# A change to a kernel

A Trainium2 kernel in raw Bass. Each change is traced through the code before it is run; then its result is given, and at the end why.

## The inputs

The reference program's inputs, by name, type and shape:

~~~text
x: float32 [8, 256, 128]
ctx_1024: float32 [8, 256, 128]
mask_B_ik0: int32 [8]
mask_BxS2_bk0: bool [8, 256]
L0_attn_q_w: float32 [128, 128]
L0_attn_k_w: float32 [128, 128]
L0_attn_v_w: float32 [128, 128]
L0_attn_o_w: float32 [128, 128]
L0_attn_q_b: float32 [128]
L0_attn_k_b: float32 [128]
L0_attn_v_b: float32 [128]
L0_attn_o_b: float32 [128]
L0_attn_ln_q_g: float32 [128]
L0_attn_ln_q_b: float32 [128]
L0_attn_ln_k_g: float32 [128]
L0_attn_ln_k_b: float32 [128]
L0_attn_ln_v_g: float32 [128]
L0_attn_ln_v_b: float32 [128]
L0_attn_beta_param: float32 [16]
L0_xattn_wq: float32 [128, 128]
L0_xattn_bq: float32 [128]
L0_xattn_wk: float32 [128, 128]
L0_xattn_bk: float32 [128]
L0_xattn_wv: float32 [128, 128]
L0_xattn_bv: float32 [128]
L0_xattn_wo: float32 [128, 128]
L0_xattn_bo: float32 [128]
L0_xattn_pos_bias: float32 [256, 256]
L0_xattn_gamma: float32 [128]
L0_xattn_beta: float32 [128]
L0_xattn_w1: float32 [128, 512]
L0_xattn_b1: float32 [512]
L0_xattn_w2: float32 [512, 128]
L0_xattn_b2: float32 [128]
L0_ffn_router_w: float32 [8, 128]
L0_ffn_rg: float32 [8, 128, 512]
L0_ffn_ru: float32 [8, 128, 512]
L0_ffn_rd: float32 [8, 512, 128]
L0_ffn_sg: float32 [128, 1024]
L0_ffn_su: float32 [128, 1024]
L0_ffn_sd: float32 [1024, 128]
L1_attn_q_w: float32 [128, 128]
L1_attn_k_w: float32 [128, 128]
L1_attn_v_w: float32 [128, 128]
L1_attn_conv_q_w: float32 [128, 4]
L1_attn_conv_k_w: float32 [128, 4]
L1_attn_conv_v_w: float32 [128, 4]
L1_attn_b_w: float32 [128, 8]
L1_attn_mix_w: float32 [128, 8]
L1_attn_mix_b: float32 [8]
L1_attn_mix_bias: float32 [8]
L1_attn_o_norm_w: float32 [16]
L1_attn_o_w: float32 [128, 128]
L1_xattn_w_q: float32 [1024, 128]
L1_xattn_b_q: float32 [1024]
L1_xattn_w_k: float32 [1024, 128]
L1_xattn_b_k: float32 [1024]
L1_xattn_w_v: float32 [1024, 128]
L1_xattn_b_v: float32 [1024]
L1_xattn_w_o: float32 [128, 1024]
L1_xattn_b_o: float32 [128]
L1_ffn_gate_w: float32 [8, 128]
L1_ffn_gate_b: float32 [8]
L1_ffn_w1: float32 [8, 128, 256]
L1_ffn_b1: float32 [8, 256]
L1_ffn_w2: float32 [8, 256, 128]
L1_ffn_b2: float32 [8, 128]
L2_attn_slope_rate: float32 [8, 1, 1]
L2_attn_qkvu_w: float32 [512, 128]
L2_attn_qkvu_b: float32 [512]
L2_attn_out_w: float32 [128, 128]
L2_attn_out_b: float32 [128]
L2_attn_theta: float32 [8, 1, 16]
L2_xattn_rms_scale: float32 [128]
L2_xattn_q_w: float32 [4, 128, 32]
L2_xattn_kv_w: float32 [2, 1, 128, 32]
L2_xattn_out_w: float32 [4, 32, 128]
L2_ffn_clip_x: float32 [1]
L2_ffn_clip_down: float32 [1]
L2_ffn_w_gate: float32 [352, 128]
L2_ffn_w_up: float32 [352, 128]
L2_ffn_w_down: float32 [128, 352]
L3_attn_Wq: float32 [128, 128]
L3_attn_bq: float32 [128]
L3_attn_Wk: float32 [128, 128]
L3_attn_bk: float32 [128]
L3_attn_Wv: float32 [128, 128]
L3_attn_bv: float32 [128]
L3_attn_Wo: float32 [128, 128]
L3_attn_bo: float32 [128]
L3_xattn_Wq: float32 [128, 128]
L3_xattn_bq: float32 [128]
L3_xattn_Wk: float32 [128, 128]
L3_xattn_bk: float32 [128]
L3_xattn_Wv: float32 [128, 128]
L3_xattn_bv: float32 [128]
L3_xattn_Wo: float32 [128, 128]
L3_xattn_bo: float32 [128]
L3_ffn_in_proj_w: float32 [384, 128]
L3_ffn_in_proj_b: float32 [384]
L3_ffn_out_proj_w: float32 [128, 128]
L3_ffn_out_proj_b: float32 [128]
L3_ffn_ln1_g: float32 [128]
L3_ffn_ln1_b: float32 [128]
L3_ffn_ln2_g: float32 [128]
L3_ffn_ln2_b: float32 [128]
L3_ffn_wg: float32 [128, 8]
L3_ffn_w1: float32 [8, 128, 512]
L3_ffn_b1: float32 [8, 512]
L3_ffn_w2: float32 [8, 512, 128]
L3_ffn_b2: float32 [8, 128]
~~~

## The kernel

This version passes the check below. Parts that the changes do not touch are left out, as marked.

~~~python
import numpy as np
import concourse.bass as bass
from concourse import mybir
F32 = mybir.dt.float32
BF16 = mybir.dt.bfloat16
I32 = mybir.dt.int32
U8 = mybir.dt.uint8
ACT = mybir.ActivationFunctionType
ALU = mybir.AluOpType
AX = mybir.AxisListType
P = 128
B, S = 8, 256
N = B * S
CH = 512
# ... lines 15 to 19 left out
        self.sem = nc.alloc_semaphore(name)
        self.base = 0
    def at(self, n):
        return self.base + n
    def advance(self, n):
        self.base += n
class Chain:
    def __init__(self, eng, sem):
        self.eng, self.sem, self.n = eng, sem, 0
    def link(self, ins):
        self.n += 1
        ins.then_inc(self.sem, 1)
        self.eng.wait_ge(self.sem, self.n)
    def step(self, ins):
        self.n += 1
        ins.then_inc(self.sem, 1)
# ... lines 36 to 38 left out
    def clear(self):
        if self.n:
            self.eng.wait_ge(self.sem, self.n)
            self.eng.sem_clear(self.sem)
            self.n = 0
class Core:
# ... lines 45 to 52 left out
    def __init__(self, nc, slots, packs):
        self.nc, self.slots, self.packs = nc, slots, packs
        self.sig = {n: Signal(nc, n) for n in self.SIGNALS}
        self.vector_chain = nc.alloc_semaphore("vector_chain")
        self.scalar_chain = nc.alloc_semaphore("scalar_chain")
        self.pool_chain = nc.alloc_semaphore("pool_chain")
        self.psum = nc.alloc_psum_tensor("psum", [P, 8, CH], F32)
        self.X = nc.alloc_sbuf_tensor("residual", [P, N], F32)
        self.CT = nc.alloc_sbuf_tensor("context", [P, N], F32)
        self.HN = nc.alloc_sbuf_tensor("normed_input", [P, N], F32)
        self.T = nc.alloc_sbuf_tensor("tiles", [P, 4, N], F32)
# ... lines 64 to 71 left out
    def w(self, name):
        pack, off, shape = self.slots[name]
        t = self.small if pack == "small" else self.big
        n = int(np.prod(shape[1:]))
        off += self.pack_base[pack] if pack != "small" else 0
        return shaped(t[:, off:off + n], shape[1:])
# ... lines 78 to 87 left out
        self.core, self.off = core, 0
    def take(self, *dims):
        n = int(np.prod(dims))
        a = self.core.work[:, self.off:self.off + n]
        self.off += n
        assert self.off <= self.core.work_words, (self.off, self.core.work_words)
        return shaped(a, dims)
# ... lines 95 to 101 left out
    for sig, _, _ in loads:
        sig.advance(16)
def pack_load(c, sig, pack, lo=0, hi=None):
# ... lines 105 to 113 left out
def norm_stage(c, src, dst, eps, centre=True, gain=None, shift=None):
    nc = c.nc
    a = Arena(c)
    sq, std, inv = a.take(N), a.take(CH), a.take(CH)
# ... lines 118 to 233 left out
def attention_stage(c, H, dh, q_src, k_src, v_src, wq, bq, wk, bk, wv, bv, wo, bo, scale=1.0,
# ... lines 235 to 241 left out
    NG = H // 2
    vg = P // (2 * dh)
    vw = dh if shared_kv else P
    U = 4
# ... lines 246 to 252 left out
    VR = {1: 8, 2: 4}.get(vg, 2)
# ... lines 254 to 256 left out
    qb, kb = a.take(2, S), a.take(2, S)
    vsb = a.take(2, S)
    vb = a.take(VR, 2, nvh * ve)
    probs = None if skip_max else a.take(2, U, S)
    raw = a.take(2, U, S) if (mask or top) else None
    rest = a.take(2, U, S) if top else None
    turned = a.take(2, 2, 2, S)
# ... lines 264 to 270 left out
    ident = c.w("identity")
    def bank(i):
        return c.psum[:, i, :]
    def pair(g):
        return c.psum[:, 2 * (g % 2):2 * (g % 2) + 2, :]
# ... lines 276 to 304 left out
    def engine(eng, step, chain=None):
# ... lines 306 to 316 left out
    with nc.Block() as block:
        @block.gpsimd
        def _(pool):
            def step(it, t, ok):
                if t < W and t % NG == 0:
                    if ok(t - 2 * NG):
                        pool.wait_ge(c.v_ready.sem, after(c.v_ready, "v", it, val_n(t - NG) - 1))
                    nc.gpsimd.tensor_copy(vsb[:, (t // NG) % 2], v_src[:, bass.ds(seq_of(it, t) * S, S)]) \
                        .then_inc(c.staged.sem, 1)
                g = t - 1
                if top and ok(g):
                    pool.wait_ge(c.probs_ready.sem, after(c.probs_ready, "g", it, g))
                    nc.gpsimd.tensor_tensor(probs[:, g % 2], probs[:, g % 2], rest[:, g % 2], ALU.subtract) \
                        .then_inc(c.probs_picked.sem, 1)
# ... lines 331 to 436 left out
        def _(act):
            def step(it, t, ok):
                g = t
                if g < W and starts_tile(g):
                    i = g % NG // gpt
                    for n, (dst, b, src) in enumerate(((kb, bk, 6), (qb, bq, 7))):
                        act.wait_ge(c.qk_ready.sem, c.qk_ready.base + it * 2 * per["q"] + 2 * tile_n(g) + n + 1)
                        nc.scalar.activation(dst[:, tile_n(g) % 2, :], bank(src)[:, 0:S], ACT.Identity,
                                             bias=0.0 if b is None else b[:, i:i + 1]).then_inc(c.qk_taken.sem, 1)
# ... lines 446 to 461 left out
                if ok(g) and skip_max:
# ... lines 463 to 465 left out
                    for head in range(2):
                        h = g % NG * 2 + head
                        ins = nc.scalar.activation(turned[:, g % 2, head].rearrange("p t s -> p (t s)"),
                                                   pair(g)[:, head, :], ACT.Exp, scale=head_scale[:, h:h + 1])
                    ins.then_inc(c.probs_ready.sem, 1)
                elif ok(g):
# ... lines 472 to 474 left out
                    for u in range(U):
                        src = raw[:, g % 2, u, :] if mask else scores(g)[:, u, :]
                        ins = nc.scalar.activation(probs[:, g % 2, u, :], src, ACT.Exp,
                                                   bias=nbias[:, g % 2, u:u + 1], scale=scale,
                                                   accum_out=sums[:, g % 4, u:u + 1])
                        if top:
                            ins = nc.scalar.activation(rest[:, g % 2, u, :], raw[:, g % 2, u, :], ACT.Exp,
                                                       bias=nbias[:, g % 2, u:u + 1], scale=scale,
# ... lines 483 to 486 left out
        def _(dve):
            chain = Chain(dve, c.vector_chain)
            def maxima(it, g):
# ... lines 490 to 507 left out
                if mask:
                    for u in range(U):
                        ins = nc.vector.tensor_tensor_reduce(raw[:, s, u, :], scores(g)[:, u, :],
# ... lines 511 to 517 left out
            def step(it, t, ok):
# ... lines 519 to 525 left out
                if g < W and starts_values(g):
# ... lines 527 to 529 left out
                    if bv is None:
                        ins = nc.vector.tensor_copy(dst, src)
                    else:
                        lo = g % NG // vg * P
                        b = bv[:, lo:lo + vw].rearrange("p (h e) -> p h e", e=dh).unsqueeze(1)
                        ins = nc.vector.tensor_tensor(dst, src, b.broadcast_to([P, 2, nvh, dh]), ALU.add)
                    ins.then_inc(c.v_taken.sem, 1)
                k = t - TURN
                if ok(k) and not skip_max:
# ... lines 539 to 545 left out
                    if not top:
                        dve.wait_ge(c.probs_turned.sem, c.probs_turned.base + it * 2 * W + 2 * k + 2)
                        if ok(k - 2):
                            dve.wait_ge(c.mixed_ready.sem, after(c.mixed_ready, "g", it, k - 2))
                        nc.vector.tensor_copy(turned[:, k % 2, 1].rearrange("p t s -> p (t s)"), bank(5)) \
                            .then_inc(c.turned_copied.sem, 1)
                m = t - MIX
                if ok(m):
                    dve.wait_ge(c.mixed_ready.sem, after(c.mixed_ready, "g", it, m))
# ... lines 555 to 558 left out
                    inv = rsum[:, m % 4, :].rearrange("p (h q) -> p h q", q=2).unsqueeze(3)
                    nc.vector.tensor_tensor(dst, mixed.rearrange("p (h q) d -> p h q d", q=2)[:, :, :, 0:dh],
                                            inv.broadcast_to([P, 2, 2, dh]), ALU.mult) \
                        .then_inc(c.mixed_taken.sem, 1)
                o = t - OUT
                if ok(o) and ends_output(o):
                    dve.wait_ge(c.out_product.sem, after(c.out_product, "o", it, out_n(o)))
                    xs = c.X[:, bass.ds(seq_of(it, o) * S, S)]
                    bias = 0.0 if bo is None or o % NG >= vg else bo
# ... lines 568 to 570 left out
            if n_p:
                dve.wait_ge(c.aux_p.sem, c.aux_p.at(n_p))
# ... lines 573 to 583 left out
def l2_stage(c, tensors):
    nc = c.nc
    a = Arena(c)
    sq, norm, inv = a.take(len(tensors), N), a.take(len(tensors), CH), a.take(len(tensors), CH)
# ... lines 588 to 592 left out
    with nc.Block() as block:
        @block.scalar
        def _(act):
            for t, i in steps:
                nc.scalar.activation(sq[:, t, ch[i]], tensors[t][:, ch[i]], ACT.Square).then_inc(c.aux_s.sem, 1)
            for t in range(len(tensors)):
                act.wait_ge(c.aux_pe.sem, c.aux_pe.at(t + 1))
                nc.scalar.activation(norm[:, t, :], c.psum[:, t, :], ACT.Sqrt).then_inc(c.aux_s2.sem, 1)
        @block.tensor
        def _(pe):
# ... lines 603 to 608 left out
            for n, (t, i) in enumerate(steps):
                if i == 0:
                    pe.wait_ge(c.aux_v.sem, c.aux_v.at(t + 1))
                if n >= 4:
                    pe.wait_ge(c.aux_v2.sem, c.aux_v2.at(n - 3))
                nc.tensor.matmul(c.psum[:, 4 + n % 4, :], avg[group[i], :], inv[group[i], t, :], start=True,
                                 stop=True, tile_position=(i * G, 0)).then_inc(c.aux_pe2.sem, 1)
        @block.vector
        def _(dve):
            chain = Chain(dve, c.vector_chain)
            for t in range(len(tensors)):
                dve.wait_ge(c.aux_s2.sem, c.aux_s2.at(t + 1))
                chain.link(nc.vector.tensor_scalar(norm[:, t, :], norm[:, t, :], 1e-6, None, ALU.max))
                nc.vector.reciprocal(inv[:, t, :], norm[:, t, :]).then_inc(c.aux_v.sem, 1)
            for n, (t, i) in enumerate(steps):
                dve.wait_ge(c.aux_pe2.sem, c.aux_pe2.at(n + 1))
                nc.vector.scalar_tensor_tensor(tensors[t][:, ch[i]], tensors[t][:, ch[i]], float(P // G),
                                               c.psum[:, 4 + n % 4, :], ALU.mult, ALU.mult).then_inc(c.aux_v2.sem, 1)
            chain.clear()
    for s, n in ((c.aux_s, len(steps)), (c.aux_s2, len(tensors)), (c.aux_pe, len(tensors)), (c.aux_pe2, len(steps)),
                 (c.aux_v, len(tensors)), (c.aux_v2, len(steps))):
        s.advance(n)
def layer0_attention(c):
# ... lines 632 to 644 left out
    with nc.Block() as block:
        @block.scalar
        def _(act):
            chain = Chain(act, c.scalar_chain)
            chain.link(nc.scalar.activation(c.work[:, 0:16], beta, ACT.Abs))
            chain.link(nc.scalar.activation(c.work[:, 16:32], c.work[:, 0:16], ACT.Exp, scale=-1.0))
            nc.scalar.activation(c.work[:, 32:48], c.work[:, 16:32], ACT.Ln, bias=c.w("one")).then_inc(c.aux_s.sem, 1)
            act.wait_ge(c.aux_s.sem, c.aux_s.at(1))
            chain.clear()
        @block.vector
        def _(dve):
# ... lines 656 to 661 left out
            chain.clear()
    c.aux_s.advance(1)
    pad = c.w("pad8")
    attention_stage(c, 16, 8, c.T[:, 3, :], qn, vn, [pad[:, t, :] for t in range(4)], None,
                    [pad[:, t, :] for t in range(4)], None, c.w("L0a_wv"), c.w("L0a_bv"), [c.w("L0a_wo")],
                    c.w("L0a_bo"), head_scale=beta, skip_max=True, residual2=c.HN)
def add_stage(c, dst, one, other):
    nc = c.nc
    lo, hi = slice(0, N * 5 // 8), slice(N * 5 // 8, N)
    with nc.Block() as block:
        @block.vector
        def _(dve):
            nc.vector.tensor_tensor(dst[:, lo], one[:, lo], other[:, lo], ALU.add)
# ... lines 675 to 680 stand in the diff
    emb = c.T[:, 3, :]
    add_stage(c, emb, c.HN, c.CT)
    sq, k, v = c.T[:, 0, :], c.T[:, 1, :], c.T[:, 2, :]
    project_stage(c, [([emb], [c.w("L0x_wq")], c.w("L0x_bq"), ACT.Sigmoid, sq, None),
                      ([emb], [c.w("L0x_wk")], c.w("L0x_bk"), None, k, None),
                      ([emb], [c.w("L0x_wv")], c.w("L0x_bv"), None, v, None)])
# ... lines 687 to 697 stand in the diff
            chain = Chain(dve, c.vector_chain)
            chain.link(nc.vector.tensor_tensor(w, c.w("L0x_pos"), c.w("L0x_band"), ALU.mult))
            chain.link(nc.vector.reduce_max(wmax, w, AX.X))
            nc.vector.tensor_scalar(nwmax, wmax, -1.0, None, ALU.mult).then_inc(c.aux_v.sem, 1)
            for t in range(2):
                dve.wait_ge(c.aux_pe.sem, c.aux_pe.at(2 * t + 2))
# ... lines 704 to 738 stand in the diff
            for j in range(2):
# ... lines 740 to 757 stand in the diff
    project_stage(c, [([sq], [c.w("L0x_wo")], c.w("L0x_bo"), None, k, emb)])
    norm_stage(c, k, c.HN, "eps5", gain=c.w("L0x_gamma"), shift=c.w("L0x_beta"))
    w1, b1, w2 = c.w("L0x_w1"), c.w("L0x_b1"), c.w("L0x_w2")
    hidden = [c.T[:, t, :] for t in range(4)]
    project_stage(c, [([c.HN], [w1[:, t * P:(t + 1) * P]], b1[:, t:t + 1], ACT.Relu, hidden[t], None)
                      for t in range(4)])
    project_stage(c, [(hidden, [w2[:, t, :] for t in range(4)], c.w("L0x_b2"), None, c.HN, c.HN)])
    norm_stage(c, c.HN, c.HN, "eps5", gain=c.w("L0x_gamma"), shift=c.w("L0x_beta"))
    add_stage(c, c.X, c.X, c.HN)
E = 8
NT = N // P
def route_stage(c, src, router, bias, w_t, a, mode, capacity=None):
    nc = c.nc
    ident = c.w("identity")
    logits, p, t1, t2, first, second, weight, chosen = [a.take(NT, E) for _ in range(8)]
    before = a.take(NT, E)
    m, r = a.take(NT), a.take(NT)
    falling = c.w("falling").unsqueeze(1).broadcast_to([P, NT, E])
    ps = c.psum[:, 0, 0:NT * E].rearrange("p (t e) -> p t e", e=E)
    def over(x):
        return x.unsqueeze(2).broadcast_to([P, NT, E])
    with nc.Block() as block:
        @block.tensor
        def _(pe):
# ... lines 782 to 784 left out
            if capacity is not None:
                pe.wait_ge(c.aux_v2.sem, c.aux_v2.at(1))
                flat = chosen.rearrange("p t e -> p (t e)")
                nc.tensor.matmul(c.psum[:, 1, 0:P], c.w("upper"), flat, start=True, stop=True)
                nc.tensor.matmul(c.psum[:, 2, 0:P], c.w("ones"), flat, start=True, stop=True) \
                    .then_inc(c.aux_pe2.sem, 1)
            pe.wait_ge(c.aux_v3.sem, c.aux_v3.at(1))
            for t in range(NT):
                mm = nc.tensor.transpose(c.psum[0:E, 4 + t // 4, (t % 4) * P:(t % 4 + 1) * P], weight[:, t, :], ident)
            mm.then_inc(c.aux_pe3.sem, 1)
        @block.gpsimd
        def _(pool):
            nc.gpsimd.memset(w_t, 0.0).then_inc(c.aux_p.sem, 1)
        @block.scalar
        def _(act):
            act.wait_ge(c.aux_v.sem, c.aux_v.at(1))
            nc.scalar.activation(p, t1, ACT.Exp).then_inc(c.aux_s.sem, 1)
            act.wait_ge(c.aux_p.sem, c.aux_p.at(1))
            act.wait_ge(c.aux_pe3.sem, c.aux_pe3.at(1))
            for i in range(NC):
                nc.scalar.copy(w_t[0:E, i * CH:(i + 1) * CH], c.psum[0:E, 4 + i, :])
        @block.vector
        def _(dve):
# ... lines 808 to 810 left out
            if bias is None:
                ch.link(v.tensor_copy(logits, ps))
            else:
                ch.link(v.tensor_tensor(logits, ps, bias.unsqueeze(1).broadcast_to([P, NT, E]), ALU.add))
            ch.link(v.reduce_max(m, logits, AX.X))
            v.tensor_tensor(t1, logits, over(m), ALU.subtract).then_inc(c.aux_v.sem, 1)
            dve.wait_ge(c.aux_s.sem, c.aux_s.at(1))
            ch.link(v.reduce_sum(m, p, AX.X))
            ch.link(v.reciprocal(r, m))
            ch.link(v.tensor_tensor(p, p, over(r), ALU.mult))
            def likeliest(q, one_hot):
                ch.link(v.reduce_max(m, q, AX.X))
                ch.link(v.tensor_tensor(t1, q, over(m), ALU.is_equal))
                ch.link(v.tensor_tensor(t1, t1, falling, ALU.mult))
                ch.link(v.reduce_max(m, t1, AX.X))
                ch.link(v.tensor_tensor(one_hot, t1, over(m), ALU.is_equal))
# ... lines 827 to 838 left out
            if capacity is not None:
                v.memset(before[:, 0, :], 0.0).then_inc(c.aux_v2.sem, 1)
                dve.wait_ge(c.aux_pe2.sem, c.aux_pe2.at(1))
# ... lines 842 to 847 left out
                v.tensor_tensor(weight, weight, t1, ALU.mult).then_inc(c.aux_v3.sem, 1)
            else:
                v.memset(before[:, 0, :], 0.0).then_inc(c.aux_v3.sem, 1)
            dve.wait_ge(c.aux_v3.sem, c.aux_v3.at(1))
# ... lines 852 to 857 left out
def expert_stage(c, src, experts, w_t, a, out_bias=None):
# ... lines 859 to 876 left out
    with nc.Block() as block:
        @block.tensor
        def _(pe):
            with pe.Fori(0, NC) as i:
                x = src[:, bass.ds(i * CH, CH)]
                u0, e0, r0 = i * NU, i * NE, i * NR
                for n in range(NU + LAG):
                    if n < NU:
                        e, t = units[n]
                        if t == 0 and experts[e][0] is not None:
                            r = routed.index(e)
                            pe.wait_ge(c.aux_s2.sem, c.aux_s2.base + r0 + r)
                            nc.tensor.matmul(c.psum[:, 6, :], pick[:, experts[e][0], :],
                                             w_t[:, bass.ds(i * CH, CH)], start=True, stop=True) \
                                .then_inc(c.aux_pe3.sem, 1)
                        depth = 2 if gated else 4
# ... lines 893 to 931 left out
        def _(dve):
            chain = Chain(dve, c.vector_chain)
            with dve.Fori(0, NC) as i:
                u0, e0, r0 = i * NU, i * NE, i * NR
                def take(e):
                    dve.wait_ge(c.aux_pe2.sem, c.aux_pe2.base + u0 + (e + 1) * per_expert)
                    if experts[e][0] is None:
                        src_ = c.psum[:, 4 + e % 2, :]
                    else:
                        r = routed.index(e)
                        dve.wait_ge(c.aux_s2.sem, c.aux_s2.base + r0 + r + 1)
                        src_ = part[:, e % 2, :]
                        chain.link(nc.vector.tensor_tensor(src_, c.psum[:, 4 + e % 2, :], wb[:, r % 2, :], ALU.mult))
                    if e == 0:
                        ins = nc.vector.tensor_copy(acc, src_)
                    else:
                        ins = nc.vector.tensor_tensor(acc, acc, src_, ALU.add)
                    ins.then_inc(c.aux_v2.sem, 1)
                    dve.wait_ge(c.aux_v2.sem, c.aux_v2.base + e0 + e + 1)
                for n in range(NU):
# ... lines 952 to 954 left out
                    if gated:
                        dve.wait_ge(c.aux_s.sem, c.aux_s.base + u0 + n + 1)
                        dve.wait_ge(c.aux_pe.sem, c.aux_pe.base + 2 * (u0 + n) + 2)
                        ins = nc.vector.tensor_tensor(hid[:, n % 4, :], act_buf[:, n % 2, :],
                                                      c.psum[:, gate_bank(n) + 1, :], ALU.mult)
                    else:
                        dve.wait_ge(c.aux_pe.sem, c.aux_pe.base + u0 + n + 1)
                        ins = nc.vector.tensor_scalar(hid[:, n % 4, :], c.psum[:, gate_bank(n), :],
# ... lines 963 to 997 left out
def turn_stage(c, groups):
    nc = c.nc
    ident = c.w("identity")
    def bank(n, k):
        return c.psum[:, n % 8, 0:k * P].rearrange("p (k x) -> p k x", x=P)
    with nc.Block() as block:
        @block.tensor
        def _(pe):
            for n, (views, _) in enumerate(groups):
                if n >= 8:
                    sig = c.product_taken if n % 2 == 0 else c.product_taken_v
# ... lines 1009 to 1027 left out
def conv_stage(c, tensors, taps):
# ... lines 1029 to 1031 left out
    with nc.Block() as block:
        @block.vector
        def _(dve):
            chain = Chain(dve, c.vector_chain)
            for x, w, y in zip(tensors, taps, acc):
# ... lines 1037 to 1040 left out
                for back in range(1, K):
                    ins = nc.vector.scalar_tensor_tensor(ys[:, :, back:], xs[:, :, 0:S - back],
# ... lines 1043 to 1055 left out
def layer1_attention(c):
    nc = c.nc
    H, D = 8, 16
    first = c.slots["causal"][1]
# ... lines 1060 to 1068 left out
    qt, kt, vbt, _, vt = [a.take(2, B, P) for _ in range(5)]
    gates, gsum = a.take(NT, 2 * H), a.take(NT, H)
    lengths, inv = a.take(2, 2 * B * H), a.take(2, 2 * B * H)
    mark = a.off
    GT = 16
# ... lines 1074 to 1077 left out
    for src, dst in ((q, qt), (k, kt), (v, vt)):
# ... lines 1079 to 1155 left out
        for src, dst in ((q2, q_r), (k2, k_r)):
# ... lines 1157 to 1161 left out
    C = 4
# ... lines 1163 to 1168 left out
        base = sum(NCH * (C - x) * D for x in range(1, back))
        return flat[:, base:base + NCH * (C - back) * D].rearrange("p (n i d) -> p n i d", i=C - back, d=D)
    def entries(first, n=1):
# ... lines 1172 to 1207 left out
    staged = c.T[:, 2, N - 4 * GT * D:].rearrange("p (n r t d) -> p n r t d", n=2, r=2, d=D)
# ... lines 1209 to 1399 left out
def layer2_attention(c):
    nc = c.nc
    H, D = 8, 16
# ... lines 1403 to 1417 left out
    vsb, vb = a.take(2, S), a.take(2, H, P)
# ... lines 1419 to 1422 left out
    qb, kb = qk[:, :, 0:2, :], qk[:, :, 2:4, :]
    en = a.take(4, 2 * S)
    LAG = 2
    with nc.Block() as block:
        @block.gpsimd
        def _(pool):
            nc.gpsimd.memset(vb, 0.0).then_inc(c.aux_v.sem, 1)
            with pool.Fori(0, B // 2) as i:
                for s in range(2):
# ... lines 1432 to 1434 left out
                    for t, (q, k) in enumerate(((q0, k0), (q1, k1))):
                        nc.gpsimd.tensor_tensor(qb[:, s, t, :], q[:, src], trig[:, t, :], ALU.mult)
                        ins = nc.gpsimd.tensor_tensor(kb[:, s, t, :], k[:, src], trig[:, t, :], ALU.mult)
# ... lines 1438 to 1473 left out
        def _(act):
            for h in range(H):
                ins = nc.scalar.activation(decay[:, h, :], c.w("L2a_lower").rearrange("p t s -> p (t s)"), ACT.Exp,
                                           scale=c.w("L2a_slope")[:, h:h + 1])
# ... lines 1478 to 1484 left out
        def _(dve):
            dve.wait_ge(c.aux_s.sem, c.aux_s.at(1))
            dve.wait_ge(c.aux_v.sem, c.aux_v.at(1))
            with dve.Fori(0, B // 2) as i:
                for s in range(2):
# ... lines 1490 to 1493 left out
                    for kt in range(2):
                        dst = vb[:, kt].rearrange("p h x -> p (h x)")
                        dst = bass.AP(tensor=dst.tensor, offset=dst.offset, ap=[dst.ap[0], [P + D, H], [1, D]])
                        ins = nc.vector.tensor_tensor(dst, c.psum[:, 7, kt * P:(kt + 1) * P]
# ... lines 1498 to 1520 left out
def layer2_cross(c):
# ... lines 1522 to 1530 left out
    for src, name, dst in ((c.HN, "q", c.T[:, 0, :]), (c.T[:, 3, :], "k", c.T[:, 1, :])):
# ... lines 1532 to 1561 left out
    ident = c.w("identity")
# ... lines 1563 to 1566 left out
def layer2_mlp(c):
    nc = c.nc
    I = 352
# ... lines 1570 to 1576 left out
    ident = a.take(P // 2).bitcast(BF16)
# ... lines 1578 to 1585 left out
    with nc.Block() as block:
# ... lines 1587 to 1596 left out
        def _(dve):
# ... lines 1598 to 1620 left out
            dve.wait_ge(c.aux_p.sem, c.aux_p.at(1))
# ... lines 1622 to 1633 left out
    turned = c.psum[:, 0:4, :].rearrange("p a x -> p (a x)").bitcast(BF16)
# ... lines 1635 to 1649 left out
    with nc.Block() as block:
# ... lines 1651 to 1660 left out
        def _(act):
            for n, (i, t) in enumerate(units):
# ... lines 1663 to 1665 left out
                nc.scalar.activation(part[0:rows[t], n % 2, :], c.psum[0:rows[t], 2 * (n % 4), :], ACT.Silu,
                                     scale=ws[0:rows[t], t:t + 1]).then_inc(c.aux_s.sem, 1)
        @block.vector
        def _(dve):
            for n, (i, t) in enumerate(units):
# ... lines 1671 to 1677 left out
    with nc.Block() as block:
        @block.vector
        def _(dve):
# ... lines 1681 to 1683 left out
            for t in range(3):
                ch.link(v.tensor_reduce(peak[0:rows[t], t:t + 1], hidden[t][0:rows[t], :], AX.X, ALU.max,
                                        apply_absolute_value=True))
            v.reduce_max(amax[:, 2:3], peak[:, 0:3], AX.X).then_inc(c.aux_v.sem, 1)
            dve.wait_ge(c.aux_p.sem, c.aux_p.at(1))
            ch.link(v.tensor_tensor(xs[:, 2:3], amax[:, 3:4], sigm[:, 1:2], ALU.mult))
            ch.link(v.tensor_scalar(xs[:, 3:4], xs[:, 2:3], float(1.0 / 127.0), None, ALU.mult))
            ch.link(v.reciprocal(xs[:, 2:3], xs[:, 3:4]))
            ch.link(v.tensor_scalar(ws[:, 7:8], ws[:, 6:7], xs[:, 3:4], None, ALU.mult))
            for t in range(3):
                h = hidden[t][0:rows[t], :]
                ch.link(v.tensor_scalar(h, h, xs[0:rows[t], 2:3], MAGIC, ALU.mult, ALU.add))
                ch.link(v.tensor_scalar(h, h, MAGIC, 127.0, ALU.subtract, ALU.min))
                ch.link(v.tensor_scalar(hq[t][0:rows[t], :], h, -128.0, None, ALU.max))
            ch.clear()
        @block.gpsimd
        def _(pool):
            pool.wait_ge(c.aux_v.sem, c.aux_v.at(1))
            nc.gpsimd.partition_all_reduce(amax[:, 3:4], amax[:, 2:3], P, bass.bass_isa.ReduceOp.max) \
                .then_inc(c.aux_p.sem, 1)
    c.aux_v.advance(1)
    c.aux_p.advance(1)
# ... lines 1706 to 1720 left out
def layer3_attention(c):
# ... lines 1722 to 1724 left out
    wq, wk = c.w("L3a_wq"), c.w("L3a_wk")
    attention_stage(c, 16, 8, c.HN, c.HN, c.HN, [wq[:, t, :] for t in range(4)], c.w("L3a_bq"),
                    [wk[:, t, :] for t in range(4)], c.w("L3a_bk"), c.w("L3a_wv"), c.w("L3a_bv"), [c.w("L3a_wo")],
                    c.w("L3a_bo"), scale=float(8 ** -0.5), top=32)
def layer3_cross(c):
    nc = c.nc
    H, D = 16, 8
    J = S // H
    norm_stage(c, c.X, c.HN, "eps5")
    q, k = c.T[:, 0, :], c.T[:, 1, :]
# ... lines 1735 to 1814 stand in the diff
        s.advance(B * n)
    project_stage(c, [([q], [c.w("L3x_wo")], c.w("L3x_bo"), None, c.X, c.X)])
def position_attention(c, q, k, v, out, scale):
    nc = c.nc
    a = Arena(c)
    prod, less, ex = a.take(2, N), a.take(2, N), a.take(2, N)
    weighted = a.take(N)
    m, total, inv, mix = a.take(2, S), a.take(S), a.take(S), a.take(S)
    def scores(s):
        return c.psum[:, 4 * s:4 * s + 4, :].rearrange("p a x -> p (a x)")
# ... lines 1825 to 1828 left out
    def run(eng, step, chain=None):
        step(0, 0, True, False)
        if chain is not None:
            chain.clear()
        with eng.Fori(0, (B - 2) // 2) as i:
            step(i * 2 + 1, 1, True, True)
            step(i * 2 + 2, 0, True, True)
            if chain is not None:
                chain.clear()
        step(B - 1, 1, False, True)
        step(B, 0, False, True)
        if chain is not None:
            chain.clear()
    is_last = lambda l: isinstance(l, int) and l == B
    with nc.Block() as block:
        @block.gpsimd
        def _(pool):
            def product(l, s):
                nc.gpsimd.tensor_tensor(grid(prod[:, s]), grid(k),
                                        q[:, bass.ds(l * S, S)].unsqueeze(1).broadcast_to([P, B, S]), ALU.mult) \
                    .then_inc(c.aux_p.sem, 1)
            def step(l, s, more, before):
                if more:
                    if before:
                        pool.wait_ge(c.aux_pe.sem, c.aux_pe.base + l)
                    product(l + 1, 1 - s)
                if before:
                    pool.wait_ge(c.aux_s.sem, c.aux_s.base + l)
                    pool.wait_ge(c.aux_v2.sem, c.aux_v2.base + l)
                    nc.gpsimd.tensor_tensor(weighted, ex[:, 1 - s], v, ALU.mult).then_inc(c.aux_p2.sem, 1)
            product(0, 0)
            run(pool, step)
        @block.tensor
        def _(pe):
            def step(l, s, more, before):
                if is_last(l):
                    return
                pe.wait_ge(c.aux_p.sem, c.aux_p.base + l + 1)
                if before:
                    pe.wait_ge(c.aux_v3.sem, c.aux_v3.base + l)
                for i in range(NC):
                    mm = nc.tensor.matmul(c.psum[:, 4 * s + i, :], c.w("L3f_heads"), prod[:, s, i * CH:(i + 1) * CH],
                                          start=True, stop=True)
                mm.then_inc(c.aux_pe.sem, 1)
            run(pe, step)
        @block.scalar
        def _(act):
            def step(l, s, more, before):
                if is_last(l):
                    return
                act.wait_ge(c.aux_v3.sem, c.aux_v3.base + l + 2)
                nc.scalar.activation(ex[:, s], less[:, s], ACT.Exp, scale=scale).then_inc(c.aux_s.sem, 1)
            run(act, step)
        @block.vector
        def _(dve):
            chain = Chain(dve, c.vector_chain)
            nc.vector.memset(m[:, 0], 0.0).then_inc(c.aux_v3.sem, 1)
            nc.vector.memset(m[:, 1], 0.0).then_inc(c.aux_v2.sem, 1)
            dve.wait_ge(c.aux_v3.sem, c.aux_v3.base + 1)
            dve.wait_ge(c.aux_v2.sem, c.aux_v2.base + 1)
            def step(l, s, more, before):
                if not is_last(l):
                    dve.wait_ge(c.aux_pe.sem, c.aux_pe.base + l + 1)
                    chain.link(nc.vector.reduce_max(m[:, s], last(scores(s)), AX.X))
                    if before:
                        dve.wait_ge(c.aux_s.sem, c.aux_s.base + l)
                    nc.vector.tensor_tensor(grid(less[:, s]), grid(scores(s)),
                                            m[:, s].unsqueeze(1).broadcast_to([P, B, S]),
                                            ALU.subtract).then_inc(c.aux_v3.sem, 1)
                if before:
                    dve.wait_ge(c.aux_s.sem, c.aux_s.base + l)
                    chain.link(nc.vector.reduce_sum(total, last(ex[:, 1 - s]), AX.X))
                    chain.step(nc.vector.reciprocal(inv, total))
                    dve.wait_ge(c.aux_p2.sem, c.aux_p2.base + l)
                    nc.vector.reduce_sum(mix, last(weighted), AX.X).then_inc(c.aux_v2.sem, 1)
                    dve.wait_ge(c.aux_v2.sem, c.aux_v2.base + l + 1)
                    chain.all_but(0)
                    chain.link(nc.vector.tensor_tensor(out[:, bass.ds((l - 1) * S, S)], mix, inv, ALU.mult))
# ... lines 1907 to 1911 left out
def layer3_block(c):
# ... lines 1913 to 1915 left out
    w, bias = c.w("L3f_win"), c.w("L3f_bin")
# ... lines 1917 to 1923 left out
    both = a.take(E, P)
# ... lines 1925 to 2034 left out
def lay_out(a):
# ... lines 2036 to 2083 left out
    nothing = np.zeros(8, np.float32)
# ... lines 2085 to 2089 left out
    after = np.arange(S)[None, :] > np.arange(S)[:, None]
# ... lines 2091 to 2105 left out
    w, bias = a["L2_attn_qkvu_w"].reshape(4, P, P), a["L2_attn_qkvu_b"].reshape(4, P)
# ... lines 2107 to 2204 left out
~~~

## The check

Each version is built for the chip and then run in the instruction-level simulator with its race detector on. The run must end, and the outputs must be finite and agree with the reference within bounds. A version can fail by a data race, a semaphore race, a deadlock, NaN or inf, wrong values, a read of memory that it has not written, or a refusal by the build. The simulator fills memory that was never written with NaN and refuses most reads of bytes that still belong to an earlier tile. The race detector takes semaphore waits and drains, with what follows from them, as order. Queue order serves between TensorE's matmuls and transposes, except in the row-tile case below; on another engine it does not order a compute instruction's write after an earlier compute instruction's read, whatever the distance. It also counts as data races, when nothing orders them, two engines on one PSUM bank and 32-partition quadrant, reads included; two matmuls from different row tiles of one tiling mode into one bank and quadrant; and two Pool instructions in which different Q7 cores both read or both write the same 16 partitions, the cores being counted from each operand's start partition. A wait on an engine's compute instruction covers its earlier compute instructions. Most reads of SBUF or PSUM bytes last written under another tensor's name are refused, padding included.

## Change 1, to the kernel above

~~~diff
--- before.py
+++ after.py
@@ -675,6 +675,24 @@
         @block.gpsimd
         def _(pool):
             nc.gpsimd.tensor_tensor(dst[:, hi], one[:, hi], other[:, hi], ALU.add)
+def sequence_pipeline(eng, step, depth, chain=None):
+    def plain(l):
+        step(l, l % 2, lambda j: 0 <= l - j < B)
+    first = depth
+    pairs = (B - first) // 2
+    for l in range(first):
+        plain(l)
+    if chain is not None:
+        chain.clear()
+    with eng.Fori(0, pairs) as i:
+        for n in range(2):
+            step(i * 2 + (first + n), (first + n) % 2, lambda j: True)
+        if chain is not None:
+            chain.clear()
+    for l in range(first + 2 * pairs, B + depth):
+        plain(l)
+    if chain is not None:
+        chain.clear()
 def layer0_cross(c):
     nc = c.nc
     norm_stage(c, c.X, c.HN, "eps5")
@@ -687,11 +705,13 @@
     a = Arena(c)
     w, ew, ewT = a.take(2, S), a.take(2, S), a.take(2, S)
     wmax, nwmax = a.take(2), a.take(2)
-    kmax, nkmax = a.take(1), a.take(1)
-    ek, ekv = a.take(S), a.take(S)
+    kmax, nkmax = a.take(2, 1), a.take(2, 1)
+    ek, ekv = a.take(2, S), a.take(2, S)
     ekT, ekvT = a.take(2, P), a.take(2, P)
     rden, ratio = a.take(S), a.take(S)
     ident = c.w("identity")
+    def pair(s):
+        return c.psum[:, 2:4, :] if s else c.psum[:, 6:8, :]
     with nc.Block() as block:
         @block.vector
         def _(dve):
@@ -704,35 +724,52 @@
                 ins = nc.vector.tensor_copy(ewT[:, t, :], c.psum[:, 4 + t, 0:S])
             chain.link(ins)
             chain.clear()
-            with dve.Fori(0, B) as b:
-                chain.link(nc.vector.reduce_max(kmax, k[:, bass.ds(b * S, S)], AX.X))
-                nc.vector.tensor_scalar(nkmax, kmax, -1.0, None, ALU.mult).then_inc(c.aux_v2.sem, 1)
-                dve.wait_ge(c.aux_pe2.sem, c.aux_pe2.base + b * 2 + 2)
-                nc.vector.tensor_copy(ekvT, c.psum[:, 1, 0:S].rearrange("p (t d) -> p t d", t=2)) \
-                    .then_inc(c.aux_v3.sem, 1)
-                dve.wait_ge(c.aux_pe3.sem, c.aux_pe3.base + b * 2 + 2)
-                chain.link(nc.vector.reciprocal(rden, c.psum[:, 2, 0:S]))
-                chain.link(nc.vector.tensor_tensor(ratio, c.psum[:, 3, 0:S], rden, ALU.mult))
-                q = sq[:, bass.ds(b * S, S)]
-                chain.link(nc.vector.tensor_tensor(q, q, ratio, ALU.mult))
-                chain.clear()
+            def step(l, s, has):
+                if has(0):
+                    chain.link(nc.vector.reduce_max(kmax[:, s], k[:, bass.ds(l * S, S)], AX.X))
+                    nc.vector.tensor_scalar(nkmax[:, s], kmax[:, s], -1.0, None, ALU.mult).then_inc(c.aux_v2.sem, 1)
+                if has(1):
+                    dve.wait_ge(c.aux_pe2.sem, c.aux_pe2.base + l * 2)
+                    if has(2):
+                        dve.wait_ge(c.aux_pe3.sem, c.aux_pe3.base + l * 2 - 2)
+                    nc.vector.tensor_copy(ekvT, c.psum[:, 1, 0:S].rearrange("p (t d) -> p t d", t=2)) \
+                        .then_inc(c.aux_v3.sem, 1)
+                if has(2):
+                    dve.wait_ge(c.aux_pe3.sem, c.aux_pe3.base + l * 2 - 2)
+                    chain.link(nc.vector.reciprocal(rden, pair(s)[:, 0, 0:S]))
+                    chain.link(nc.vector.tensor_tensor(ratio, pair(s)[:, 1, 0:S], rden, ALU.mult))
+                    q = sq[:, bass.ds((l - 2) * S, S)]
+                    nc.vector.tensor_tensor(q, q, ratio, ALU.mult).then_inc(c.aux_v.sem, 1)
+                    dve.wait_ge(c.aux_v.sem, c.aux_v.base + l)
+            sequence_pipeline(dve, step, 2, chain)
         @block.scalar
         def _(act):
             act.wait_ge(c.aux_v.sem, c.aux_v.at(1))
             for t in range(2):
                 nc.scalar.activation(ew[:, t, :], w[:, t, :], ACT.Exp, bias=nwmax[:, t:t + 1]) \
                     .then_inc(c.aux_s.sem, 1)
-            with act.Fori(0, B) as b:
-                act.wait_ge(c.aux_v2.sem, c.aux_v2.base + b + 1)
-                nc.scalar.activation(ek, k[:, bass.ds(b * S, S)], ACT.Exp, bias=nkmax).then_inc(c.aux_s2.sem, 1)
-                act.wait_ge(c.aux_pe2.sem, c.aux_pe2.base + b * 2 + 1)
-                nc.scalar.copy(ekT, c.psum[:, 0, 0:S].rearrange("p (t d) -> p t d", t=2)) \
-                    .then_inc(c.aux_s3.sem, 1)
+            def step(l, s, has):
+                if has(0):
+                    act.wait_ge(c.aux_v2.sem, c.aux_v2.base + l + 1)
+                    if has(2):
+                        act.wait_ge(c.aux_pe2.sem, c.aux_pe2.base + l * 2 - 2)
+                    nc.scalar.activation(ek[:, s], k[:, bass.ds(l * S, S)], ACT.Exp, bias=nkmax[:, s]) \
+                        .then_inc(c.aux_s2.sem, 1)
+                if has(1):
+                    act.wait_ge(c.aux_pe2.sem, c.aux_pe2.base + l * 2 - 1)
+                    if has(2):
+                        act.wait_ge(c.aux_pe3.sem, c.aux_pe3.base + l * 2 - 2)
+                    nc.scalar.copy(ekT, c.psum[:, 0, 0:S].rearrange("p (t d) -> p t d", t=2)) \
+                        .then_inc(c.aux_s3.sem, 1)
+            sequence_pipeline(act, step, 2)
         @block.gpsimd
         def _(pool):
-            with pool.Fori(0, B) as b:
-                pool.wait_ge(c.aux_s2.sem, c.aux_s2.base + b + 1)
-                nc.gpsimd.tensor_tensor(ekv, ek, v[:, bass.ds(b * S, S)], ALU.mult).then_inc(c.aux_p.sem, 1)
+            def step(l, s, has):
+                if has(0):
+                    pool.wait_ge(c.aux_s2.sem, c.aux_s2.base + l + 1)
+                    nc.gpsimd.tensor_tensor(ekv[:, s], ek[:, s], v[:, bass.ds(l * S, S)], ALU.mult) \
+                        .then_inc(c.aux_p.sem, 1)
+            sequence_pipeline(pool, step, 2)
         @block.tensor
         def _(pe):
             pe.wait_ge(c.aux_s.sem, c.aux_s.at(2))
@@ -740,18 +777,27 @@
                 for t in range(2):
                     nc.tensor.transpose(c.psum[:, 4 + j, t * P:(t + 1) * P], ew[:, t, j * P:(j + 1) * P], ident) \
                         .then_inc(c.aux_pe.sem, 1)
-            with pe.Fori(0, B) as b:
-                for n, (src, sig) in enumerate(((ek, c.aux_s2), (ekv, c.aux_p))):
-                    pe.wait_ge(sig.sem, sig.base + b + 1)
+            def step(l, s, has):
+                if not has(1):
+                    return
+                for n, (src, sig, out) in enumerate(((ek, c.aux_s2, c.aux_s3), (ekv, c.aux_p, c.aux_v3))):
+                    pe.wait_ge(sig.sem, sig.base + l)
+                    if has(2):
+                        pe.wait_ge(out.sem, out.base + l - 1)
                     for t in range(2):
-                        mm = nc.tensor.transpose(c.psum[:, n, t * P:(t + 1) * P], src[:, t * P:(t + 1) * P], ident)
+                        mm = nc.tensor.transpose(c.psum[:, n, t * P:(t + 1) * P], src[:, 1 - s, t * P:(t + 1) * P],
+                                                 ident)
                     mm.then_inc(c.aux_pe2.sem, 1)
+                if has(3):
+                    pe.wait_ge(c.aux_v.sem, c.aux_v.base + l - 2)
                 for n, (src, sig) in enumerate(((ekT, c.aux_s3), (ekvT, c.aux_v3))):
-                    pe.wait_ge(sig.sem, sig.base + b + 1)
+                    pe.wait_ge(sig.sem, sig.base + l)
                     for t in range(2):
-                        mm = nc.tensor.matmul(c.psum[:, 2 + n, 0:S], src[:, t, :], ewT[:, t, :],
+                        mm = nc.tensor.matmul(pair(s)[:, n, 0:S], src[:, t, :], ewT[:, t, :],
                                               start=(t == 0), stop=(t == 1))
                     mm.then_inc(c.aux_pe3.sem, 1)
+            sequence_pipeline(pe, step, 2)
+    c.aux_v.advance(B)
     for s, n in ((c.aux_v, 1), (c.aux_s, 2), (c.aux_pe, 4), (c.aux_v2, B), (c.aux_v3, B), (c.aux_s2, B),
                  (c.aux_s3, B), (c.aux_p, B), (c.aux_pe2, 2 * B), (c.aux_pe3, 2 * B)):
         s.advance(n)
@@ -1735,80 +1781,107 @@
     project_stage(c, [([c.HN], [c.w("L3x_wq")], c.w("L3x_bq"), None, q, None),
                       ([c.CT], [c.w("L3x_wk")], c.w("L3x_bk"), None, k, None)])
     a = Arena(c)
-    qb, kb, ctx_b = a.take(S), a.take(S), a.take(S)
-    vb, probs, ex, turned = a.take(2, P), a.take(2, S), a.take(2, S), a.take(2, S)
-    m, r = a.take(2, H), a.take(2, H)
+    qb, kb, ctx_b = a.take(2, S), a.take(2, S), a.take(2, S)
+    vb, probs, ex, turned = a.take(2, 2, P), a.take(2, 2, S), a.take(2, 2, S), a.take(2, S)
+    m, r, inv = a.take(2, H), a.take(2, H), a.take(2, H)
     ident, kmask, vmask = c.w("identity"), c.w("L3x_kmask"), c.w("L3x_vmask")
     scale = float(D ** -0.5)
     def by_head(x):
         return x.rearrange("p (j h) -> p h j", h=H)
     def over(x):
         return x.unsqueeze(1).broadcast_to([P, J, H])
+    def bank(s, t):
+        return c.psum[:, 6 * s + t, 0:S]
     with nc.Block() as block:
         @block.gpsimd
         def _(pool):
-            with pool.Fori(0, B) as b:
-                pool.wait_ge(c.mixed_ready.sem, c.mixed_ready.base + b)
-                nc.gpsimd.tensor_copy(qb, q[:, bass.ds(b * S, S)])
-                nc.gpsimd.tensor_tensor(kb, k[:, bass.ds(b * S, S)], kmask, ALU.mult)
-                nc.gpsimd.tensor_copy(ctx_b, c.CT[:, bass.ds(b * S, S)]).then_inc(c.staged.sem, 1)
+            def step(l, s, has):
+                if has(2):
+                    pool.wait_ge(c.proj_ready.sem, c.proj_ready.base + l - 1)
+                if has(0):
+                    nc.gpsimd.tensor_copy(qb[:, s], q[:, bass.ds(l * S, S)])
+                    nc.gpsimd.tensor_tensor(kb[:, s], k[:, bass.ds(l * S, S)], kmask, ALU.mult)
+                    nc.gpsimd.tensor_copy(ctx_b[:, s], c.CT[:, bass.ds(l * S, S)]).then_inc(c.staged.sem, 1)
+            sequence_pipeline(pool, step, 2)
         @block.tensor
         def _(pe):
-            with pe.Fori(0, B) as b:
-                pe.wait_ge(c.staged.sem, c.staged.base + b + 1)
-                for t in range(2):
-                    nc.tensor.matmul(c.psum[:, t, 0:S], qb[:, t * P:(t + 1) * P], kb, start=True, stop=True) \
-                        .then_inc(c.scores_ready.sem, 1)
-                for t in range(2):
-                    mm = nc.tensor.matmul(c.psum[:, 2, t * P:(t + 1) * P], ctx_b[:, t * P:(t + 1) * P],
-                                          c.w("L3x_wv"), start=True, stop=True)
-                mm.then_inc(c.proj_ready.sem, 1)
-                for t in range(2):
-                    pe.wait_ge(c.probs_picked.sem, c.probs_picked.base + 2 * b + t + 1)
-                    for s in range(2):
-                        mm = nc.tensor.transpose(c.psum[:, 3 + s, t * P:(t + 1) * P], probs[:, t, s * P:(s + 1) * P],
-                                                 ident)
-                mm.then_inc(c.probs_turned.sem, 1)
-                pe.wait_ge(c.turned_copied.sem, c.turned_copied.base + 2 * b + 2)
-                for s in range(2):
-                    mm = nc.tensor.matmul(c.psum[:, 5, 0:S], vb[:, s, :], turned[:, s, :], start=(s == 0),
-                                          stop=(s == 1))
-                mm.then_inc(c.mixed_ready.sem, 1)
+            def step(l, s, has):
+                if has(0):
+                    pe.wait_ge(c.staged.sem, c.staged.base + l + 1)
+                    if has(2):
+                        pe.wait_ge(c.scores_max.sem, c.scores_max.base + 2 * l - 2)
+                    for t in range(2):
+                        nc.tensor.matmul(bank(s, t), qb[:, s, t * P:(t + 1) * P], kb[:, s], start=True, stop=True) \
+                            .then_inc(c.scores_ready.sem, 1)
+                    if has(1):
+                        pe.wait_ge(c.v_taken.sem, c.v_taken.base + l)
+                    for t in range(2):
+                        mm = nc.tensor.matmul(c.psum[:, 2, t * P:(t + 1) * P], ctx_b[:, s, t * P:(t + 1) * P],
+                                              c.w("L3x_wv"), start=True, stop=True)
+                    mm.then_inc(c.proj_ready.sem, 1)
+                if has(1):
+                    for t in range(2):
+                        pe.wait_ge(c.probs_picked.sem, c.probs_picked.base + 2 * l - 1 + t)
+                        for kt in range(2):
+                            mm = nc.tensor.transpose(c.psum[:, 3 + kt, t * P:(t + 1) * P],
+                                                     probs[:, 1 - s, t, kt * P:(kt + 1) * P], ident)
+                    mm.then_inc(c.probs_turned.sem, 1)
+                    pe.wait_ge(c.turned_copied.sem, c.turned_copied.base + 2 * l)
+                    if has(2):
+                        pe.wait_ge(c.mixed_taken.sem, c.mixed_taken.base + l - 1)
+                    for kt in range(2):
+                        mm = nc.tensor.matmul(c.psum[:, 5, 0:S], vb[:, 1 - s, kt, :], turned[:, kt, :],
+                                              start=(kt == 0), stop=(kt == 1))
+                    mm.then_inc(c.mixed_ready.sem, 1)
+            sequence_pipeline(pe, step, 2)
         @block.scalar
         def _(act):
-            with act.Fori(0, B) as b:
-                for t in range(2):
-                    act.wait_ge(c.scores_max.sem, c.scores_max.base + 2 * b + t + 1)
-                    nc.scalar.activation(ex[:, t, :], probs[:, t, :], ACT.Exp, scale=scale) \
-                        .then_inc(c.probs_ready.sem, 1)
-                act.wait_ge(c.probs_turned.sem, c.probs_turned.base + b + 1)
-                for s in range(2):
-                    nc.scalar.copy(turned[:, s, :], c.psum[:, 3 + s, 0:S]).then_inc(c.turned_copied.sem, 1)
-                act.wait_ge(c.mixed_ready.sem, c.mixed_ready.base + b + 1)
-                nc.scalar.copy(q[:, bass.ds(b * S, S)], c.psum[:, 5, 0:S]).then_inc(c.mixed_taken.sem, 1)
+            def step(l, s, has):
+                if has(0):
+                    for t in range(2):
+                        act.wait_ge(c.scores_max.sem, c.scores_max.base + 2 * l + t + 1)
+                        nc.scalar.activation(ex[:, s, t, :], probs[:, s, t, :], ACT.Exp, scale=scale) \
+                            .then_inc(c.probs_ready.sem, 1)
+                if has(1):
+                    act.wait_ge(c.probs_turned.sem, c.probs_turned.base + l)
+                    if has(2):
+                        act.wait_ge(c.mixed_ready.sem, c.mixed_ready.base + l - 1)
+                    for kt in range(2):
+                        nc.scalar.copy(turned[:, kt, :], c.psum[:, 3 + kt, 0:S]).then_inc(c.turned_copied.sem, 1)
+                    act.wait_ge(c.mixed_ready.sem, c.mixed_ready.base + l)
+                    nc.scalar.copy(q[:, bass.ds((l - 1) * S, S)], c.psum[:, 5, 0:S]).then_inc(c.mixed_taken.sem, 1)
+            sequence_pipeline(act, step, 2)
         @block.vector
         def _(dve):
             chain = Chain(dve, c.vector_chain)
             v = nc.vector
-            with dve.Fori(0, B) as b:
-                for t in range(2):
-                    dve.wait_ge(c.scores_ready.sem, c.scores_ready.base + 2 * b + t + 1)
-                    chain.link(v.reduce_max(m[:, t, :], by_head(c.psum[:, t, 0:S]), AX.X))
-                    v.tensor_tensor(probs[:, t, :].rearrange("p (j h) -> p j h", h=H),
-                                    c.psum[:, t, 0:S].rearrange("p (j h) -> p j h", h=H), over(m[:, t, :]),
-                                    ALU.subtract).then_inc(c.scores_max.sem, 1)
-                dve.wait_ge(c.proj_ready.sem, c.proj_ready.base + b + 1)
-                chain.link(v.tensor_tensor(vb, c.psum[:, 2, 0:S].rearrange("p (t x) -> p t x", x=P),
-                                           c.w("L3x_bv").unsqueeze(1).broadcast_to([P, 2, P]), ALU.add))
-                chain.link(v.tensor_tensor(vb, vb, vmask.unsqueeze(1).broadcast_to([P, 2, P]), ALU.mult))
-                for t in range(2):
-                    dve.wait_ge(c.probs_ready.sem, c.probs_ready.base + 2 * b + t + 1)
-                    chain.link(v.reduce_sum(r[:, t, :], by_head(ex[:, t, :]), AX.X))
-                    chain.link(v.reciprocal(r[:, t, :], r[:, t, :]))
-                    v.tensor_tensor(probs[:, t, :].rearrange("p (j h) -> p j h", h=H),
-                                    ex[:, t, :].rearrange("p (j h) -> p j h", h=H), over(r[:, t, :]),
-                                    ALU.mult).then_inc(c.probs_picked.sem, 1)
-                chain.clear()
+            def step(l, s, has):
+                if has(0):
+                    if has(2):
+                        dve.wait_ge(c.mixed_ready.sem, c.mixed_ready.base + l - 1)
+                    for t in range(2):
+                        dve.wait_ge(c.scores_ready.sem, c.scores_ready.base + 2 * l + t + 1)
+                        chain.link(v.reduce_max(m[:, t, :], by_head(bank(s, t)), AX.X))
+                        v.tensor_tensor(probs[:, s, t, :].rearrange("p (j h) -> p j h", h=H),
+                                        bank(s, t).rearrange("p (j h) -> p j h", h=H), over(m[:, t, :]),
+                                        ALU.subtract).then_inc(c.scores_max.sem, 1)
+                    dve.wait_ge(c.proj_ready.sem, c.proj_ready.base + l + 1)
+                    ins = v.tensor_tensor(vb[:, s], c.psum[:, 2, 0:S].rearrange("p (t x) -> p t x", x=P),
+                                          c.w("L3x_bv").unsqueeze(1).broadcast_to([P, 2, P]), ALU.add)
+                    ins.then_inc(c.v_taken.sem, 1)
+                    dve.wait_ge(c.v_taken.sem, c.v_taken.base + l + 1)
+                    chain.step(v.tensor_tensor(vb[:, s], vb[:, s], vmask.unsqueeze(1).broadcast_to([P, 2, P]),
+                                               ALU.mult))
+                if has(1):
+                    for t in range(2):
+                        dve.wait_ge(c.probs_ready.sem, c.probs_ready.base + 2 * l - 1 + t)
+                        chain.link(v.reduce_sum(r[:, t, :], by_head(ex[:, 1 - s, t, :]), AX.X))
+                        chain.link(v.reciprocal(inv[:, t, :], r[:, t, :]))
+                        v.tensor_tensor(probs[:, 1 - s, t, :].rearrange("p (j h) -> p j h", h=H),
+                                        ex[:, 1 - s, t, :].rearrange("p (j h) -> p j h", h=H), over(inv[:, t, :]),
+                                        ALU.mult).then_inc(c.probs_picked.sem, 1)
+            sequence_pipeline(dve, step, 2, chain)
+    c.v_taken.advance(B)
     for s, n in ((c.staged, 1), (c.scores_ready, 2), (c.scores_max, 2), (c.probs_ready, 2), (c.probs_picked, 2),
                  (c.proj_ready, 1), (c.probs_turned, 1), (c.turned_copied, 2), (c.mixed_ready, 1),
                  (c.mixed_taken, 1)):
~~~

### Trace

1. Hunks in order.
 - New `sequence_pipeline`: runs `step` over l, with slot `s = l % 2` and a predicate `has`.
 - Layer 0 cross buffers: `kmax`, `nkmax`, `ek`, `ekv` get two slots. `pair(s)` is PSUM banks 2,3 for s=1 and 6,7 for s=0.
 - Layer 0 cross vector: `kmax`, `ekvT`, the division and the q product, with `aux_v` now incremented per sequence.
 - Layer 0 cross scalar and Pool: `ek`, `ekT`, `ekv`, on `aux_s2`, `aux_s3`, `aux_p`.
 - Layer 0 cross tensor: transposes into banks 0,1, products into `pair(s)`, on `aux_pe2`, `aux_pe3`; then `c.aux_v.advance(B)`.
 - Layer 3 cross: two slots for `qb`, `kb`, `ctx_b`, `vb`, `probs`, `ex`; new `inv`; `bank(s, t)` is 0,1 or 6,7; new use of `v_taken`.

2. The driver. With B=8 and depth 2, `first = 2` and `pairs = 3`. Plain steps are 0 and 1; the loop runs l = 2,3 then 4,5 then 6,7; plain steps 8 and 9 follow. In the loop `has` is always true. For j up to 2 that is correct, as l >= 2. For j=3 at l=2 it is true although sequence -1 does not exist. The only such use is `pe.wait_ge(c.aux_v.sem, c.aux_v.base + l - 2)`, which at l=2 waits for base+0 and passes at once. No hang there.

3. Semaphore counts in layer 0 cross. `aux_v` gets 1 from `nwmax`, then one per q product. The product at l=2 is the first of them, giving 2, and `dve.wait_ge(c.aux_v.sem, c.aux_v.base + l)` asks for 2. At l=9 it gives 9. The advances are B plus 1, which is 9. The scalar engine's early wait for 1 is met by the first increment only, since later ones come from the same vector stream after work that depends on the scalar engine. Counts agree.

4. Slots of `nkmax` and `ek`. Can the vector engine overwrite `nkmax[:, 0]` at l=2 while the scalar engine reads it for l=0? Vector step 1 waits `aux_pe2 >= 2`; PE raised that after waiting `aux_s2 >= 1`, so the Exp of sequence 0 was complete. `kmax[:, 0]` was read by the vector engine's own `tensor_scalar` at l=0, and the `chain.link` of step 1 waits on a later instruction, which covers it. For `ek[:, 0]` at l=2 the scalar engine waits `aux_pe2 >= 2`; PE reaches 2 only after `aux_p >= 1`, so the Pool read and both transposes are over. `ekv[:, 0]` follows through `aux_s2 >= 3`. Closed.

5. `ekT`, `ekvT` and banks 0,1. At l=2 both copies wait `aux_pe3 >= 2`, after the two products of sequence 0. PE rewrites banks 0 and 1 at l=2 after `aux_s3 >= 1` and `aux_v3 >= 1`. Closed.

6. Which pair holds which sequence? PE returns at l=0 by `if not has(1): return`. At l=1 it handles sequence 0 with s=1: `nc.tensor.matmul(pair(s)[:, n, 0:S], ...)` writes banks 2 and 3. At l=2 it handles sequence 1 with s=0 and writes banks 6 and 7. So sequence j goes to `pair((j+1) % 2)`.
 The vector engine handles sequence l-2 at step l. At l=2 that is sequence 0, with s=0: `nc.vector.reciprocal(rden, pair(s)[:, 0, 0:S])` reads bank 6. Sequence 0 lies in bank 2. The reader takes the pair that PE fills in its own step 2, with sequence 1.

7. Is the read of bank 6 at l=2 ordered with PE's write of bank 6 at l=2? Before the read the vector engine waits `aux_pe2 >= 4` and `aux_pe3 >= 2`. The first covers the transposes of step 2; the second covers only the products of step 1. The step 2 product raises `aux_pe3` to 3, which this read does not wait for.
 In the other direction, before the bank 6 product PE waits `aux_s2 >= 2`, `aux_s3 >= 1`, `aux_p >= 2`, `aux_v3 >= 1`, then base+0 on `aux_v`, then `aux_s3 >= 2`. The second `aux_s3` increment comes from the scalar copy at l=2, which follows `aux_v2 >= 3`, `aux_pe2 >= 3` and `aux_pe3 >= 2`. The third `aux_v2` increment precedes the reciprocal in the vector stream. None of these depends on the reciprocal. Nothing orders the TensorE write and the VectorE read of bank 6, on all four quadrants.
 The PSUM page of the Trainium skill says such a pair on one bank and quadrant raises a collision and is not arbitrated by the hardware.

8. Bank 7 at l=2. The product there waits `aux_v3 >= 2`, raised by the `ekvT` copy just before the division. The `ratio` read of `pair(s)[:, 1, 0:S]` comes after that increment, so it too is unordered with the write. At l=4 the wait for `aux_v >= base + 2` protects against the read of step 2, not against the read of step 4 itself. The fault repeats at each step from 2 to 8.
 At l=9 PE does nothing, and the vector engine reads banks 2,3, last written at PE step 7 with sequence 6. Sequence 7 is therefore divided with another sequence's numbers. Values are wrong as well.

9. Could the read of step 2 be refused as unwritten instead? The whole of PSUM is one tensor, `psum`, so the name is the same. Earlier stages use high banks: `bank(src)` in the preceding attention stage takes 6 and 7, and 256 words of each are read there. The bytes are therefore written already, and an unwritten read is unlikely.

10. Layer 3 cross, briefly. Scores in `bank(s, t)` and the reads by `bank(s, t)` are in the same step, so the parity agrees. At l=2 PE waits `scores_max >= 2`, both reads of sequence 0. `probs[:, 0]` and `vb[:, 0]` are rewritten after `mixed_ready >= 1`, sequence 0 complete. Bank 2 is rewritten after `v_taken >= l`. Banks 3,4 are rewritten by transposes after PE itself waited `turned_copied` in the previous step. Bank 5 waits `mixed_taken >= l - 1`. Pool staging at l=2 waits `proj_ready >= 1`, raised after the score products of sequence 0. `ex[:, 0]` at l=2 is written after `scores_max >= 5`, whose vector instruction follows the step 1 reads. The `vmask` product in place is ordered behind the add by the `v_taken` wait. Nothing fails here.

11. Deadlock in layer 0 cross: PE step 2 needs only copies of step 2, which need `aux_pe3 >= 2` from PE step 1. The chain advances, so no hang precedes the fault.

12. Weighing. The first fault met is in layer 0 cross at l=2: the producer and the consumer both use `pair(s)` though they treat sequences one step apart. The missing order exists on every schedule, so a data race on PSUM banks 6 and 7 is forecast; wrong finite values are the consequence ranked behind it.

Verdict before the run: it fails with a data race (chance of passing: 3 in 100).

### Result

The version failed with a data race.

~~~text
PsumBankConflict: PSUM bank conflict (core 0): DVE READ(psum) and the earlier PE WRITE(psum) both use PSUM bank 6, partitions 0-31, and nothing orders them: the earlier instruction is PE instruction #974 and engine DVE is only synchronized with PE instructions through #972.
Prior Instruction I-2207 :  PE Matmult out=[dt.float32@psum_set+3072:[[4096, 128], [1, 256]]] in=[dt.float32@work_set+1280:[[16896, 128], [1, 256]], dt.float32@work_set+2696:[[16896, 128], [1, 128]]] start_tensor_calc=False stop_tensor_calc=True tile_size=(128, 128) tile_position=(0, 0)  update:S[aux_pe3]++1
Current Instruction I-1970 : DVE Reciprocal wait:S[aux_pe3]>=R[DVE_tmp_1965] out=[dt.float32@work_set+3080:[[16896, 128], [1, 256]]] in=[dt.float32@psum_set+3072:[[4096, 128], [1, 256]]]  update:S[vector_chain]++1
~~~

## Trying a fix

Steps 6 and 7 found it: DVE's `Reciprocal` reads bank 6 through `pair(s)`, which PE #974 fills one sequence later, while DVE is synchronized only through #972. A repair must read `pair(1 - s)`, and PE's `aux_v` wait, one short for that parity, becomes `l - 1`.

~~~diff
--- before.py
+++ after.py
@@ -737,6 +737,6 @@
                 if has(2):
                     dve.wait_ge(c.aux_pe3.sem, c.aux_pe3.base + l * 2 - 2)
-                    chain.link(nc.vector.reciprocal(rden, pair(s)[:, 0, 0:S]))
-                    chain.link(nc.vector.tensor_tensor(ratio, pair(s)[:, 1, 0:S], rden, ALU.mult))
+                    chain.link(nc.vector.reciprocal(rden, pair(1 - s)[:, 0, 0:S]))
+                    chain.link(nc.vector.tensor_tensor(ratio, pair(1 - s)[:, 1, 0:S], rden, ALU.mult))
                     q = sq[:, bass.ds((l - 2) * S, S)]
                     nc.vector.tensor_tensor(q, q, ratio, ALU.mult).then_inc(c.aux_v.sem, 1)
@@ -790,5 +790,5 @@
                     mm.then_inc(c.aux_pe2.sem, 1)
                 if has(3):
-                    pe.wait_ge(c.aux_v.sem, c.aux_v.base + l - 2)
+                    pe.wait_ge(c.aux_v.sem, c.aux_v.base + l - 1)
                 for n, (src, sig) in enumerate(((ekT, c.aux_s3), (ekvT, c.aux_v3))):
                     pe.wait_ge(sig.sem, sig.base + l)
~~~

Sequence l-2 is now read where PE step l-1 put it. PE step l rewrites the pair read at vector step l-1, whose q product brings `aux_v` to `base + l - 1`; with `l - 2`, the first product of step 8 would stay unordered. At l=2 the wait asks for 1, already given by `nwmax`. No cycle arises, since vector step l-1 needs only PE steps up to l-1. Left-out lines and layer 3 cross carry the remaining risk. Chance of passing: 91 in 100.

The patched version passed the check.

The run confirms that reading `pair(1 - s)` with a PE wait at `l - 1` orders the banks and gives right values; the patched version was not run on a chip. It cures the fault and keeps the pipeline. PE waits for the q product, one instruction past the `ratio` product, the last PSUM read. The "must" of the try is too strict: PE could instead write `pair(1 - s)` and the vector engine keep `pair(s)`. The two hunks were not tested alone, so the forecast's step 8 race is argued only.

## Why change 1 failed

The rule that decides the case, two engines on one PSUM bank and quadrant with nothing ordering them, comes from the check and the Trainium skill's PSUM page. In the original loop the next sequence's transposes, and so its products, waited through `aux_s2` and `aux_v2` for an `nkmax` instruction issued after `chain.clear()`.

A chip is harmed too: that page gives `PSUM_COLLISION` and wrong data on overlap, and the pairing is wrong anyway (not run).

The trace in hindsight. Steps 6 and 7 decided it, with the right bank and counts.

Step 11 is false where it says "PE step 2 needs only copies of step 2". That step also waits `aux_s2` and `aux_p` at base+2 and `aux_s3` and `aux_v3` at base+1, all from step 1; its conclusion that no hang comes first stands.

Step 8 left unsaid that with the right pair `l - 2` would be one short. Up to step 7 the `aux_s3` wait would still order the banks, through `aux_v2`; at step 8 the scalar engine no longer waits on `aux_v2`. Step 8's second fault, sequence 7 divided with sequence 6's numbers, is gone from the patched version.

Step 9's reads of banks 6 and 7 in the attention stage are printed; the matmuls that fill them there, and the order of the stages, are in left-out lines. The patched version leaves layer 3 cross unchanged, so step 10 is settled for the simulator only.

To carry over. When a loop is turned into a pipeline with double-buffered PSUM banks, write down which sequence each engine treats at one step: where both pick one of two slots by the parity of their own step, a consumer one step behind must read the other slot, and some wait of the producer, direct or through other engines, must put its rewrite of a slot after that read, in the last steps too.
